# Guarding the reuse waits of the double-buffered x loads in the V-projection phase

A Trainium2 kernel in raw Bass, reviewed for correctness before it was run.

## The reference

~~~python
import numpy as np
import jax
import jax.numpy as jnp
def _softmax(x, axis=-1):
    return jax.nn.softmax(x, axis=axis)
def _gelu(x):
    return jax.nn.gelu(x, approximate=True)
def _silu(x):
    return jax.nn.silu(x)
def _sigmoid(x):
    return jax.nn.sigmoid(x)
def _layernorm(x, axis=-1, eps=1e-05):
    m = jnp.mean(x, axis=axis, keepdims=True)
    v = jnp.var(x, axis=axis, keepdims=True)
    return (x - m) / jnp.sqrt(v + eps)
def _scatter_add(tgt, idx, src, axis=0):
    return tgt.at[idx].add(src)
def _segment_sum(src, seg, n):
    return jax.ops.segment_sum(src, seg, n)
kernel_name = 'mk_adaln_ffn_d1_seqx_r2_156cc9'
def setup_inputs(seed: int=0):
    np.random.seed(seed)
    _w = jnp.asarray
    def _rec_inputs():
        import jax
        import jax.numpy as jnp
        _rk = jax.random.key(seed)
        x = -0.0003929 + 0.9999 * jax.random.normal(jax.random.fold_in(_rk, 1), (8, 512, 1024), jnp.float32)
        _lenS = 512 - jax.random.randint(jax.random.fold_in(_rk, 7), (8,), 0, max(1, 512 // 4) + 1, jnp.int32)
        _lenS2 = 512 - jax.random.randint(jax.random.fold_in(_rk, 8), (8,), 0, max(1, 512 // 4) + 1, jnp.int32)
        cond_1 = jax.random.uniform(jax.random.fold_in(_rk, 11), (8, 1), jnp.float32, 0.0, 1.37214)
        return (x, cond_1)
    x, cond_1 = _rec_inputs()
    def _L0_cond_setup():
        import jax, jax.numpy as jnp
        import numpy as np
        B, S, D_MODEL, NHEAD = (4, 1024, 1024, 16)
        HEAD_DIM = D_MODEL // NHEAD
        key = jax.random.key(seed)
        ks = jax.random.split(key, 6)
        scale = 1.0 / np.sqrt(D_MODEL)
        return {'hidden_states': jax.random.normal(ks[0], (B, S, D_MODEL), dtype=jnp.float32), 'attention_precision': jax.random.uniform(ks[1], (B, 1, 1), dtype=jnp.float32, minval=0.5, maxval=2.0), 'Wq': jax.random.normal(ks[2], (D_MODEL, D_MODEL), dtype=jnp.float32) * scale, 'Wk': jax.random.normal(ks[3], (D_MODEL, D_MODEL), dtype=jnp.float32) * scale, 'Wv': jax.random.normal(ks[4], (D_MODEL, D_MODEL), dtype=jnp.float32) * scale, 'Wo': jax.random.normal(ks[5], (D_MODEL, D_MODEL), dtype=jnp.float32) * scale}
    _L0_cond_all = _L0_cond_setup()
    _L0_cond_in = {k: v for k, v in _L0_cond_all.items() if k in ('Wq', 'Wk', 'Wv', 'Wo')}
    del _L0_cond_all
    def _L0_ffn_setup():
        import jax, jax.numpy as jnp
        import numpy as np
        EPS = 1e-05
        def _ternary_weight(w, eps=EPS):
            alpha = jnp.maximum(jnp.mean(jnp.abs(w)), eps)
            return jnp.clip(jnp.round(w / alpha), -1.0, 1.0) * alpha
        def _absmax_act(x, eps=EPS):
            scale = jnp.maximum(jnp.max(jnp.abs(x), axis=-1, keepdims=True), eps) / 127.0
            return jnp.clip(jnp.round(x / scale), -128.0, 127.0) * scale
        key = jax.random.key(seed)
        k1, k2, k3 = jax.random.split(key, 3)
        B, S, D_IN, D_OUT = (4, 4096, 1024, 1024)
        x = jax.random.normal(k1, (B, S, D_IN), dtype=jnp.float32)
        bound_w = 1.0 / np.sqrt(D_IN)
        weight = jax.random.uniform(k2, (D_OUT, D_IN), dtype=jnp.float32, minval=-bound_w, maxval=bound_w)
        bias = jax.random.uniform(k3, (D_OUT,), dtype=jnp.float32, minval=-bound_w, maxval=bound_w)
        return {'x': x, 'weight': weight, 'bias': bias}
    _L0_ffn_all = _L0_ffn_setup()
    _L0_ffn_in = {k: v for k, v in _L0_ffn_all.items() if k in ('weight', 'bias')}
    del _L0_ffn_all
    return {'x': x, 'cond_1': cond_1, 'L0_cond_Wq': _L0_cond_in['Wq'], 'L0_cond_Wk': _L0_cond_in['Wk'], 'L0_cond_Wv': _L0_cond_in['Wv'], 'L0_cond_Wo': _L0_cond_in['Wo'], 'L0_ffn_weight': _L0_ffn_in['weight'], 'L0_ffn_bias': _L0_ffn_in['bias']}
def reference(x, cond_1, L0_cond_Wq, L0_cond_Wk, L0_cond_Wv, L0_cond_Wo, L0_ffn_weight, L0_ffn_bias):
    import jax
    import jax.numpy as jnp
    def _L0_cond_ref(hidden_states, attention_precision, Wq, Wk, Wv, Wo):
        import jax, jax.numpy as jnp
        import numpy as np
        B, S, D_MODEL, NHEAD = (4, 1024, 1024, 16)
        HEAD_DIM = D_MODEL // NHEAD
        b, s, _ = hidden_states.shape
        def proj(x, W):
            y = jnp.einsum('bsd,ed->bse', x, W)
            return y.reshape(b, s, NHEAD, HEAD_DIM).transpose(0, 2, 1, 3)
        q = proj(hidden_states, Wq)
        k = proj(hidden_states, Wk)
        v = proj(hidden_states, Wv)
        beta = jnp.minimum(attention_precision, 4.0)[:, None]
        q = q * beta
        scores = jnp.einsum('bhqd,bhkd->bhqk', q, k) / np.sqrt(HEAD_DIM)
        causal = jnp.tril(jnp.ones((s, s), dtype=bool))
        scores = jnp.where(causal, scores, jnp.finfo(scores.dtype).min)
        attn = jax.nn.softmax(scores, axis=-1)
        out = jnp.einsum('bhqk,bhkd->bhqd', attn, v)
        out = out.transpose(0, 2, 1, 3).reshape(b, s, D_MODEL)
        return jnp.einsum('bsd,ed->bse', out, Wo)
    def _L0_ffn_ref(x, weight, bias):
        import jax, jax.numpy as jnp
        import numpy as np
        EPS = 1e-05
        def _ternary_weight(w, eps=EPS):
            alpha = jnp.maximum(jnp.mean(jnp.abs(w)), eps)
            return jnp.clip(jnp.round(w / alpha), -1.0, 1.0) * alpha
        def _absmax_act(x, eps=EPS):
            scale = jnp.maximum(jnp.max(jnp.abs(x), axis=-1, keepdims=True), eps) / 127.0
            return jnp.clip(jnp.round(x / scale), -128.0, 127.0) * scale
        q_w = _ternary_weight(weight).astype(x.dtype)
        q_x = _absmax_act(x)
        return jnp.einsum('bsi,oi->bso', q_x, q_w) + bias.astype(x.dtype)
    x = x + _L0_ffn_ref(_L0_cond_ref(x, cond_1[:, None, :], L0_cond_Wq, L0_cond_Wk, L0_cond_Wv, L0_cond_Wo), L0_ffn_weight, L0_ffn_bias)
    return x
_drawn_inputs = setup_inputs
def setup_inputs(seed=0):
    import zlib
    import numpy as np
    out = dict(_drawn_inputs(seed))
    spreads = {}
    factors = {'L0_ffn_bias': 3.095}
    for name, (base, spread) in spreads.items():
        noise = np.random.default_rng([zlib.crc32(name.encode()), seed]).standard_normal(out[name].shape)
        drawn = base * np.exp(spread * noise) if base else spread * noise
        out[name] = jnp.asarray(drawn.astype(out[name].dtype))
    for name, factor in factors.items():
        out[name] = (out[name] * factor).astype(out[name].dtype)
    return out
~~~

## The kernel before

This version deadlocked:

~~~text
DeadlockException: Deadlock detected!
simulate(): machine quiescent with 57 timeline(s) still parked — deadlock:
  core 0 I-13265: parked on SemWait { wait: SyncWait { sync_type: semaphore, id: 187, ant_name: Some("xv_hi_done"), wait_mode: sem_ge_imm, wait_value: Some(5), wait_reg: None }, receive_overhead_ns: 7 }
  core 0 I-13267: parked on DeviceAcquire { device: Engine { engine: DVE, component: WAIT_STAGE }, role: OTHER, parts: DeviceParts { mask: 65535, mode: 0 } }
  core 0 I-13269: parked on DeviceAcquire { device: Engine { engine: DVE, component: WAIT_STAGE }, role: OTHER, parts: DeviceParts { mask: 65535, mode: 0 } }
  core 0 I-13271: parked on DeviceAcquire { device: Engine { engine: DVE, component: WAIT_STAGE }, role: OTHER, parts: DeviceParts { mask: 65535, mode: 0 } }
  core 0 I-13273: parked on DeviceAcquire { device: Engine { engine: DVE, component: WAIT_STAGE }, role: OTHER, parts: DeviceParts { mask: 65535, mode: 0 } }
  core 0 I-13274: parked on DeviceAcquire { device: Engine { engine: DVE, component: WAIT_STAGE }, role: OTHER, parts: DeviceParts { mask: 65535, mode: 0 } }
  core 0 I-13276: parked on DeviceAcquire { device: Engine { engine: DVE, component: WAIT_STAGE }, role: OTHER, parts: DeviceParts { mask: 65535, mode: 0 } }
  core 0 I-13278: parked on DeviceAcquire { device: Engine { engine: DVE, component: WAIT_STAGE }, role: OTHER, parts: DeviceParts { mask: 65535, mode: 0 } }
[cut]
~~~

Parts that the change does not touch are left out, as marked.

~~~python
import concourse.bass as bass
from concourse import mybir
from contextlib import ExitStack
F32 = mybir.dt.float32
F32R = mybir.dt.float32r
BF16 = mybir.dt.bfloat16
ALU = mybir.AluOpType
ACT = mybir.ActivationFunctionType
AX = mybir.AxisListType
P = 128
B, S, D = 8, 512, 1024
DH = 64
KT = D // P
HG = 4
NG = D // DH // HG
EG = HG * DH
NBLK = HG // 2
QT = S // P
UNITS = HG * QT
STEPS = NG * B
MASKED = -3.0e38
EPS = 1e-5
MAGIC = 12582912.0
TILES = B * S // P
# ... lines 25 to 28 left out
def adaln_ffn_kernel(nc, x, xT, cond, wq, wk, wv, wo, wf, bias, out):
    oT = nc.dram_tensor("oT_scratch", (KT, P, B, S), F32, kind="Internal").ap()
    wf_scr = nc.dram_tensor("wf_scratch", (P, KT, D), BF16, kind="Internal").ap()
    v_scr = nc.dram_tensor("v_scratch", (B, QT, P, D), F32, kind="Internal").ap()
    x_scr = nc.dram_tensor("x_scratch", (B, 7, P, 2, 2, KT // 2 * P), F32, kind="Internal").ap()
    with ExitStack() as ctx:
        def sb(name, shape, dt, scope=ctx):
            return scope.enter_context(nc.sbuf_tensor(name, shape, dt))
        def sem(name):
            return ctx.enter_context(nc.semaphore(name))
# ... lines 39 to 51 left out
        HALF = D // 2
        CH = KT // 2
# ... lines 54 to 61 left out
        WS = 7 * 2 * CH * P
        XS = 7 * 2 * 2 * CH * P
# ... lines 64 to 95 left out
        PT_KEYS = 3 * P
        PT = 3 * PT_KEYS + S
# ... lines 98 to 107 left out
        proj_ps = [ctx.enter_context(nc.psum_tensor(f"proj_ps{i}", [P, S], F32)) for i in range(2)]
        s_ps = [ctx.enter_context(nc.psum_tensor(f"s_ps{i}", [P, S], F32)) for i in range(2)]
        wf_totals = s_ps[0][:, S - KT:S]
        t_ps = [ctx.enter_context(nc.psum_tensor(f"t_ps{i}", [P, S], F32)) for i in range(2)]
        o_ps = [ctx.enter_context(nc.psum_tensor(f"o_ps{i}", [P, S], F32)) for i in range(2)]
# ... lines 113 to 143 left out
        ORDER = [A11, A12, S2, S1, S3, S4, A22]
        PLACE_OF = {c: m for m, c in enumerate(ORDER)}
        M_P1, M_P2, M_P6, M_P5, M_P7, M_P3, M_P4 = range(7)
        ON_OTHER = (M_P2, M_P5, M_P3)
        K, Q = 0, 1
        EVAC = {(K, 0): 2, (Q, 0): 4, (K, 1): 6, (Q, 1): 8}
        NEV = 8
# ... lines 151 to 471 left out
            eng.tensor_tensor(o_lo[p], o_raw[p], o_hi[p].bitcast(F32), ALU.subtract).then_inc(o_lo_done, 1)
        def split_o(pool, t, p):
            o_high(pool, t, p)
            o_low_part(pool, t, p)
        def attention_out(pe, t, p, half, k):
            first = isinstance(t, int) and t < 2
            if half == 0 and k == 0:
                pe.wait_ge(o_lo_done, t + 1)
                if not first:
                    if due(count := t - 1):
                        pe.wait_ge(y_free, count)
                elif t == 0:
                    pe.wait_ge(copy_done, STEPS * 8)
                    pe.wait_ge(add_done, STEPS * 6)
                else:
                    pe.wait_ge(max_done, STEPS * UNITS)
            if first and t == 0 and half == 0:
                pe.wait_ge(wo_lo_done, k + 1)
            w = slice(half * HALF, (half + 1) * HALF)
            o = slice(k * P, (k + 1) * P)
            for i, (a, b) in enumerate(((o_lo, wo_hi), (o_hi, wo_lo), (o_hi, wo_hi))):
                mm = pe.matmul(y_ps[p][half][:, :], a[p][:, o], b[k][:, w],
                               start=(k == 0 and i == 0), stop=(k == KT - 1 and i == 2))
            if k == KT - 1:
                mm.then_inc(y_done, 1)
        def attention_out_half(pe, t, p, half):
            for k in range(KT):
                attention_out(pe, t, p, half, k)
        def quantise(dve, t, p):
            lo, sc, inv = 3 * p, 3 * p + 2, 6 + p
            for half in range(2):
                dve.wait_ge(y_done, 2 * t + half + 1)
                r = dve.tensor_reduce(stats[:, lo + half:lo + half + 1], y_ps[p][half][:, :],
                                      AX.X, ALU.max, apply_absolute_value=True)
            r.then_inc(q_chain, 1)
            n = t * 6
            dve.wait_ge(q_chain, n + 1)
            dve.tensor_tensor(stats[:, sc:sc + 1], stats[:, lo:lo + 1], stats[:, lo + 1:lo + 2], ALU.max)\
               .then_inc(q_chain, 1)
            dve.wait_ge(q_chain, n + 2)
            dve.tensor_scalar(stats[:, sc:sc + 1], stats[:, sc:sc + 1], EPS, 1.0 / 127.0, ALU.max, ALU.mult)\
               .then_inc(q_chain, 1)
            dve.wait_ge(q_chain, n + 3)
            dve.reciprocal(stats[:, inv:inv + 1], stats[:, sc:sc + 1]).then_inc(q_chain, 1)
            dve.wait_ge(q_chain, n + 4)
            for half in range(2):
                r = dve.tensor_scalar(y_int[:, half * HALF:(half + 1) * HALF], y_ps[p][half][:, :],
                                      stats[:, inv:inv + 1], MAGIC, ALU.mult, ALU.add)
            r.then_inc(y_free, 1)
            dve.wait_ge(y_free, t + 1)
            dve.tensor_scalar(y_int[:, :], y_int[:, :], MAGIC - 128.0, MAGIC + 127.0, ALU.max, ALU.min)\
               .then_inc(q_chain, 1)
            dve.wait_ge(q_chain, n + 5)
            if due(count := t - 1):
                dve.wait_ge(yt_done, count)
            dve.tensor_scalar(y_q[p], y_int[:, :], MAGIC, None, ALU.subtract).then_inc(yq_done, 1)
            dve.tensor_scalar(stats[:, sc:sc + 1], stats[:, sc:sc + 1], alpha[:, 0:1], None, ALU.mult)\
               .then_inc(q_chain, 1)
        def transpose_y(pe, t, p):
            pe.wait_ge(yq_done, t + 1)
            if isinstance(t, int) and t == 0:
                pe.wait_ge(pt_lo_done, STEPS * UNITS)
            else:
                if due(count := t):
                    pe.wait_ge(ytq_done, count)
            for k in range(KT):
                mm = pe.transpose(yt_ps[:, k * P:(k + 1) * P], y_q[p][:, k * P:(k + 1) * P], identb[:, :])
            mm.then_inc(yt_done, 1)
        def evac_yt(act, t, p):
            act.wait_ge(yt_done, t + 1)
            if due(count := t - 1):
                act.wait_ge(f_done, count)
            act.activation(yt_q[:, p, :, :].rearrange("p k q -> p (k q)"), yt_ps, ACT.Copy)\
               .then_inc(ytq_done, 1)
        def ternary(pe, t, p):
            pe.wait_ge(ytq_done, t + 1)
            if isinstance(t, int) and t == 0:
                for parity in range(2):
                    pe.wait_ge(o_sum_done[parity], STEPS * NBLK + 1)
                pe.wait_ge(wf_q_in, 16)
            else:
                if due(count := t):
                    pe.wait_ge(res_done, count)
            for half in range(2):
                w = slice(half * HALF, (half + 1) * HALF)
                for k in range(KT):
                    mm = pe.matmul(f_ps[half][:, :], yt_q[:, p, k, :], wf_q[:, k, w],
                                   start=(k == 0), stop=(k == KT - 1))
            mm.then_inc(f_done, 1)
        def load_tile(sp, t, p):
            if isinstance(t, int) and t < 2:
                sp.wait_ge(pv_done, STEPS * HG)
            else:
                if due(count := t - 1):
                    sp.wait_ge(x_bias_done, count)
            sp.dma_start(x_tile[:, p, :], x[bass.ds(t * P, P), :]).then_inc(x_tile_in[p], 16)
        def add_bias(pool, t, p):
            if isinstance(t, int) and t == 0:
                pool.wait_ge(bias_in, 16)
            if due(count := (t - p) * 8 + 16):
                pool.wait_ge(x_tile_in[p], count)
            if due(count := t - 1):
                pool.wait_ge(res_done, count)
            pool.tensor_tensor(x_bias[:, p, :], x_tile[:, p, :], bias_bc[:, :], ALU.add).then_inc(x_bias_done, 1)
        def finish(dve, t, p):
            dve.wait_ge(f_done, t + 1)
            dve.wait_ge(q_chain, t * 6 + 6)
            dve.wait_ge(x_bias_done, t + 1)
            if due(count := (t - p) * 8 + 1):
                dve.wait_ge(out_done[p], count)
            for half in range(2):
                w = slice(half * HALF, (half + 1) * HALF)
                r = dve.scalar_tensor_tensor(out=res[:, p, w], in0=f_ps[half][:, :],
                                             scalar=stats[:, 3 * p + 2:3 * p + 3], in1=x_bias[:, p, w],
                                             op0=ALU.mult, op1=ALU.add)
            r.then_inc(res_done, 1)
        def store(sp, t, p):
            sp.wait_ge(res_done, t + 1)
            sp.dma_start(out[bass.ds(t * P, P), :], res[:, p, :]).then_inc(out_done[p], 16)
        def pairs(eng, body, end=TILES // 2):
            with eng.Fori(1, end) as i:
                for p in range(2):
                    body(i * 2 + p, p)
        PAIRS = TILES // 2
        PLAIN = 2
        V_LAST = 7 * (PAIRS - PLAIN - 1)
        B11, B22, B21, T2, T1, T3, T4 = range(7)
        A21_PLAIN = S3
        B_PLAIN = [[[T2, T1], [T3, T4]], [[B11, B21], [B22, T2]]]
        V_PIECES = [(0, 1), (1, 2), (2, 4), (4, 6), (6, 8)]
        AGAIN = {9: 0, 11: 1}
        LOADS = []
        for n in range(PAIRS):
            LOADS.append((n, False))
            if n in AGAIN:
                LOADS.append((AGAIN[n], True))
        LOAD_OF = {e: i for i, e in enumerate(LOADS)}
        def parts_after(n, m):
            made = []
            if n in AGAIN:
                made.append(((AGAIN[n], True), m))
                if m >= 4:
                    made.append(((n + 1, False), m - 4))
                return made
            if n - 1 in AGAIN and m < 4:
                made.append(((n, False), m + 3))
            if n + 1 < PAIRS:
                made.append(((n + 1, False), m))
            return made
        SPLIT_COUNT = {}
        STORES = []
        for c in range(7):
            SPLIT_COUNT[(PLAIN, False), c] = 4 * PLAIN + c + 1
            STORES.append(((PLAIN, False), c))
        for n in range(PLAIN, PAIRS):
            for m in range(7):
                for e, c in parts_after(n, m):
                    SPLIT_COUNT[e, c] = 4 * PLAIN + len(STORES) + 1
                    STORES.append((e, c))
        STORE_COUNT = {k: 1 + sum(c == k[1] for _, c in STORES[:i]) for i, k in enumerate(STORES)}
        SUMMED = [e for e in LOADS if e[0] >= PLAIN or e[1]]
        xv_in = [sem(f"xv_in{i}") for i in range(2)]
        xv_first_in = [sem(f"xv_first_in{i}") for i in range(2)]
        wv_in = [sem(f"wv_in{i}") for i in range(len(V_PIECES))]
        wv_hi_done = sem("wv_hi_done")
        wv_lo_done = sem("wv_lo_done")
        wv_sum_done = sem("wv_sum_done")
        ws_hi_done = sem("ws_hi_done")
        ws_lo_done = {c: sem(f"ws{c}_lo_done") for c in (S4, S2, S1, S3)}
        xv_hi_done = sem("xv_hi_done")
        xv_lo_done = sem("xv_lo_done")
        xv_sum_done = sem("xv_sum_done")
        xv_stored = [sem(f"xv_stored{c}") for c in range(7)]
        v_half_done = sem("v_half_done")
        v_plain_done = sem("v_plain_done")
        v_plain_copied = sem("v_plain_copied")
        v_product_done = sem("v_product_done")
        v_copy_done = sem("v_copy_done")
        v_ur_done = sem("v_ur_done")
        v_sum_done = sem("v_sum_done")
        v_stored = [sem(f"v_stored{i}") for i in range(4)]
        def wv_view(c, part):
            return (wv_first if c < 4 else wv_last)[:, c % 4, part, :].rearrange("p (k e) -> p k e", e=HALF)
        def wv_quad(i, j):
            return wv_raw[:, j * CH:(j + 1) * CH, i * HALF:(i + 1) * HALF]
        def xv_quad(e, i, j):
            return xv_raw[:, LOAD_OF[e] % 2, i * CH:(i + 1) * CH, j * P:(j + 1) * P]
        def xv_part(c, part):
            return xv[:, c, part, :].rearrange("p (k s) -> p k s", s=P)
        V_TMP_A, V_TMP_U, V_TMP_R, V_TMP_P = range(4)
        bank_x, bank_w, bank_z = o_ps, t_ps[0], t_ps[1]
        V_RESULT = [(0, 0, V_TMP_A), (1, 1, V_TMP_R), (1, 0, V_TMP_U), (0, 1, V_TMP_P)]
        V_RESULT_PLAIN = [(0, 0, 0), (0, 1, 1), (1, 0, 2), (1, 1, 3)]
        PLAIN_BANKS = [s_ps + proj_ps, [bank_x[0], bank_w, bank_z, bank_x[1]]]
        def v_first(n):
            return 4 * (n - PLAIN)
        def load_xv(sp, i):
            if i >= len(LOADS):
                return
            n = LOADS[i][0]
            before = LOADS[i - 2]
            sp.wait_ge(xv_lo_done, SPLIT_COUNT[before, 6] if before in SUMMED else 4 * (before[0] + 1)) if i >= 2 else None
            if before in SUMMED:
                sp.wait_ge(xv_sum_done, 4 * SUMMED.index(before) + 4)
            t = n % 2 * 2 * P
            sp.dma_start(xv_raw[:, i % 2, :, :], xT[n // 2, :, :, t:t + 2 * P]).then_inc(xv_in[i % 2], 16)
        def load_xv_first(sp, i):
            ks = slice(i * CH, (i + 1) * CH)
            sp.dma_start(xv_raw[:, 0, ks, :], xT[0, :, ks, 0:2 * P]).then_inc(xv_first_in[i], 16)
        def load_wv(sp, i):
            for k in range(*V_PIECES[i]):
                sp.dma_start(wv_raw[:, k, :].rearrange("p (g e) -> p g e", e=EG), wv[:, :, k, :].rearrange("g p e -> p g e"))\
                  .then_inc(wv_in[i], 16)
        def store_v(sp, n, q):
            j, i, place = (V_RESULT_PLAIN if n < PLAIN else V_RESULT)[q]
            if n < PLAIN:
                sp.wait_ge(v_plain_copied, 4 * n + q + 1)
            else:
                sp.wait_ge(v_sum_done, v_first(n) + q + 1)
            sp.dma_start(v_scr[n // 2, n % 2 * 2 + j, :, i * HALF:(i + 1) * HALF], v_tmp[:, place, :])\
              .then_inc(v_stored[place], 16)
        def store_xv(sp, e, c):
            sp.wait_ge(xv_lo_done, SPLIT_COUNT[e, c])
            sp.dma_start(x_scr[e[0] // 2, c, :, e[0] % 2, :, :], xv[:, c, :, :].bitcast(F32)).then_inc(xv_stored[c], 16)
        def wv_split(eng, k, low):
            for i, c in enumerate((A11, A21_PLAIN) if k < CH else (A12, A22)):
                raw = wv_raw[:, k, i * HALF:(i + 1) * HALF]
                if low:
                    eng.wait_ge(wv_hi_done, 2 * k + i + 1)
                    eng.tensor_tensor(wv_view(c, 1)[:, k % CH, :], raw, wv_view(c, 0)[:, k % CH, :].bitcast(F32),
                                      ALU.subtract).then_inc(wv_lo_done, 1)
                else:
                    eng.activation(wv_view(c, 0)[:, k % CH, :], raw, ACT.Copy).then_inc(wv_hi_done, 1)
        WV_SUM_PLACE = {S1: (1, 1), S3: (1, 0), S2: (0, 0), S4: (0, 1)}
        WV_SUM_COUNT = {S1: 1, S3: 2, S2: 3, S4: 4}
        WS_HI_COUNT = {S4: 1, S2: 2, S1: 3, S3: 4}
        def wv_sums(dve):
            a11, a12, a21, a22 = wv_quad(0, 0), wv_quad(0, 1), wv_quad(1, 0), wv_quad(1, 1)
            dve.wait_ge(wv_lo_done, 2 * KT)
            dve.tensor_tensor(a22, a21, a22, ALU.add).then_inc(wv_sum_done, 1)
            dve.tensor_tensor(a21, a11, a21, ALU.subtract).then_inc(wv_sum_done, 1)
            dve.wait_ge(wv_sum_done, 2)
            dve.tensor_tensor(a11, a22, a11, ALU.subtract).then_inc(wv_sum_done, 1)
            dve.wait_ge(wv_sum_done, 3)
            dve.tensor_tensor(a12, a12, a11, ALU.subtract).then_inc(wv_sum_done, 1)
        def ws_high(act, c):
            act.wait_ge(wv_sum_done, WV_SUM_COUNT[c])
            if c == A21_PLAIN:
                act.wait_ge(v_plain_done, 4 * PLAIN)
            act.activation(wv_view(c, 0), wv_quad(*WV_SUM_PLACE[c]), ACT.Copy).then_inc(ws_hi_done, 1)
        def ws_low(eng, c):
            eng.wait_ge(ws_hi_done, WS_HI_COUNT[c])
            eng.tensor_tensor(wv_view(c, 1), wv_quad(*WV_SUM_PLACE[c]), wv_view(c, 0).bitcast(F32),
                              ALU.subtract).then_inc(ws_lo_done[c], 1)
        XV_PLACE = [(0, 0), (1, 1), (1, 0), (1, 1), (0, 0), (0, 1), (1, 0)]
        def xv_split_plain(eng, p, i, j, low):
            c = B_PLAIN[p][i][j]
            n = 4 * p + (2 * i + j if p == 0 else i + 2 * j)
            raw = xv_quad((p, False), i, j)
            if low:
                eng.wait_ge(xv_hi_done, n + 1)
                eng.tensor_tensor(xv_part(c, 1), raw, xv_part(c, 0).bitcast(F32), ALU.subtract).then_inc(xv_lo_done, 1)
                return
            if p == 0:
                eng.wait_ge(xv_first_in[i], 16)
            else:
                eng.wait_ge(xv_in[1], 16)
                if c == T2:
                    eng.wait_ge(v_half_done, 1)
            eng.activation(xv_part(c, 0), raw, ACT.Copy).then_inc(xv_hi_done, 1)
        def xv_split(eng, e, c, low, n=None):
            count = SPLIT_COUNT[e, c]
            raw = xv_quad(e, *XV_PLACE[c])
            if low:
                eng.wait_ge(xv_hi_done, count)
                eng.tensor_tensor(xv_part(c, 1), raw, xv_part(c, 0).bitcast(F32), ALU.subtract).then_inc(xv_lo_done, 1)
                return
            if c == 0:
                i = LOAD_OF[e]
                eng.wait_ge(xv_in[i % 2], (i + 1) // 2 * 16)
            if n is not None:
                eng.wait_ge(v_product_done, 7 * (n - PLAIN) + c + 1)
            elif c in (B11, B22):
                eng.wait_ge(v_plain_done, 6)
            elif c in (B21, T2):
                eng.wait_ge(v_plain_done, 4 * PLAIN)
            else:
                eng.wait_ge(v_plain_done, 4)
            if STORE_COUNT[e, c] > 1:
                eng.wait_ge(xv_stored[c], (STORE_COUNT[e, c] - 1) * 16)
            if c >= T2:
                eng.wait_ge(xv_sum_done, 4 * SUMMED.index(e) + {T1: 1, T3: 2, T2: 3, T4: 4}[c])
            eng.activation(xv_part(c, 0), raw, ACT.Copy).then_inc(xv_hi_done, 1)
        def xv_next(eng, n, m, low):
            for e, c in parts_after(n, m):
                used_by = n - 1 if e == (n, False) else n
                xv_split(eng, e, c, low, used_by)
        def xv_sums(pool, e):
            b11, b12, b21, b22 = xv_quad(e, 0, 0), xv_quad(e, 0, 1), xv_quad(e, 1, 0), xv_quad(e, 1, 1)
            done = 4 * SUMMED.index(e)
            pool.wait_ge(xv_lo_done, SPLIT_COUNT[e, B11])
            pool.tensor_tensor(b11, b12, b11, ALU.subtract).then_inc(xv_sum_done, 1)
            pool.tensor_tensor(b12, b22, b12, ALU.subtract).then_inc(xv_sum_done, 1)
            pool.wait_ge(xv_lo_done, SPLIT_COUNT[e, B22])
            pool.wait_ge(xv_sum_done, done + 2)
            pool.tensor_tensor(b22, b22, b11, ALU.subtract).then_inc(xv_sum_done, 1)
            pool.wait_ge(xv_lo_done, SPLIT_COUNT[e, B21])
            pool.wait_ge(xv_sum_done, done + 3)
            pool.tensor_tensor(b21, b21, b22, ALU.subtract).then_inc(xv_sum_done, 1)
        def v_plain_slice(pe, p, j, i, k):
            c, a = B_PLAIN[p][k // CH][j], (A11, A21_PLAIN, A12, A22)[2 * (k // CH) + i]
            ks = slice(k % CH * P, (k % CH + 1) * P)
            for m, (xp, wp) in enumerate(((1, 0), (0, 1), (0, 0))):
                mm = pe.matmul(PLAIN_BANKS[p][2 * j + i][:, :], xv[:, c, xp, ks], wv_view(a, wp)[:, k % CH, :],
                               start=(k == 0 and m == 0), stop=(k == KT - 1 and m == 2))
            return mm
        def v_plain(pe):
            for k in range(KT):
                pe.wait_ge(wv_lo_done, 2 * k + 2)
                if k % CH == 0:
                    pe.wait_ge(xv_lo_done, 2 * (k // CH) + 2)
                for j in range(2):
                    for i in range(2):
                        mm = v_plain_slice(pe, 0, j, i, k)
                        if k == KT - 1:
                            mm.then_inc(v_plain_done, 1)
                if k == CH - 1:
                    mm.then_inc(v_half_done, 1)
            for j in range(2):
                pe.wait_ge(xv_lo_done, 4 + 2 * j + 2)
                for i in range(2):
                    for k in range(KT):
                        mm = v_plain_slice(pe, 1, j, i, k)
                    mm.then_inc(v_plain_done, 1)
        def v_product(pe, n, c):
            done = v_first(n)
            pe.wait_ge(xv_lo_done, SPLIT_COUNT[(n, False), c])
            if n == PLAIN and c in ws_lo_done:
                pe.wait_ge(ws_lo_done[c], 1)
            if c == A11:
                bank = bank_x[n % 2]
                if n < PLAIN + 2:
                    pe.wait_ge(v_plain_copied, 4 + (1 if n % 2 == 0 else 4))
                else:
                    pe.wait_ge(v_sum_done, done - 4)
            elif c == S4:
                bank = bank_w
                if n == PLAIN:
                    pe.wait_ge(v_plain_copied, 4 + 2)
                else:
                    pe.wait_ge(v_sum_done, done - 1)
            elif c == A12:
                bank = bank_z
                if n == PLAIN:
                    pe.wait_ge(v_plain_copied, 4 + 3)
                else:
                    pe.wait_ge(v_copy_done, done)
            elif c == S2:
                bank = bank_x[n % 2]
                pe.wait_ge(v_copy_done, done + 1)
            elif c == S1:
                bank = bank_z
                pe.wait_ge(v_sum_done, done + 1)
            elif c == S3:
                bank = bank_x[n % 2]
                pe.wait_ge(v_copy_done, done + 2)
            else:
                bank = bank_z
                pe.wait_ge(v_copy_done, done + 3)
            for k in range(CH):
                ks = slice(k * P, (k + 1) * P)
                for m, (xp, wp) in enumerate(((1, 0), (0, 1), (0, 0))):
                    mm = pe.matmul(bank[:, :], xv[:, c, xp, ks], wv_view(c, wp)[:, k, :],
                                   start=(k == 0 and m == 0 and c not in (S2, S3)), stop=(k == CH - 1 and m == 2),
                                   skip_group_check=(c in (S2, S3)))
            mm.then_inc(v_product_done, 1)
        def v_plain_copy(act, n, q):
            act.wait_ge(v_plain_done, 4 * n + q + 1)
            if n >= 1:
                act.wait_ge(v_stored[q], 16 * n)
            act.activation(v_tmp[:, q, :], PLAIN_BANKS[n][q][:, :], ACT.Copy).then_inc(v_plain_copied, 1)
        def v_copy(act, n, which):
            c, bank = [(A11, bank_x[n % 2]), (S2, bank_x[n % 2]), (S1, bank_z), (A22, bank_z)][which]
            act.wait_ge(v_product_done, 7 * (n - PLAIN) + c + 1)
            act.wait_ge(v_stored[which], 16 * n)
            act.activation(v_tmp[:, which, :], bank[:, :], ACT.Copy).then_inc(v_copy_done, 1)
        def v_sum(dve, n, q):
            place = V_RESULT[q][2]
            if q == 0:
                bank = bank_z
                dve.wait_ge(v_product_done, 7 * (n - PLAIN) + A12 + 1)
                dve.wait_ge(v_copy_done, v_first(n) + 1)
            elif q == 1:
                bank = bank_x[n % 2]
                dve.wait_ge(v_product_done, 7 * (n - PLAIN) + S3 + 1)
                dve.wait_ge(v_ur_done, n - PLAIN + 1)
            elif q == 2:
                bank = bank_w
                dve.wait_ge(v_ur_done, n - PLAIN + 1)
            else:
                bank = bank_x[n % 2]
                dve.wait_ge(v_copy_done, v_first(n) + 4)
            dve.tensor_tensor(v_tmp[:, place, :], bank[:, :], v_tmp[:, place, :], ALU.add).then_inc(v_sum_done, 1)
        def v_ur(pool, n):
# ... lines 876 to 878 left out
        WF_ABS_FROM, WF_FROM = 3, 7
# ... lines 880 to 902 left out
        def wf_ternary(dve, k, part):
# ... lines 904 to 914 left out
            else:
                dve.wait_ge(wf_chain, 5 + 2 * k)
                dve.tensor_scalar(wf_out[k % 2], raw, -1.0, None, ALU.max).then_inc(wf_q_done, 1)
        def store_wf(sp, k):
            sp.wait_ge(wf_q_done, k + 1)
# ... lines 920 to 1109 left out
        def program(eng, step):
            def it(i):
                return i, i // B, i % B
            step(eng, None, None, it(0), it(1), late_for=0)
            step(eng, None, it(0), it(1), it(2))
            for g in range(NG):
                n = g * B
# ... lines 1117 to 1122 left out
            n = STEPS - 1
            step(eng, it(n - 2), it(n - 1), it(n), None, last=True)
            step(eng, it(n - 1), it(n), None, None, last=True)
            step(eng, it(n), None, None, None, last=True)
        def pe_step(pe, older, old, now, nxt, qk_for=None, late_for=None, last=False):
            def J(*parts_of):
                if now:
# ... lines 1130 to 1219 left out
            J(26, 27)
        def act_step(act, older, old, now, nxt, qk_for=None, late_for=None, last=False):
            def E(u):
                if u >= 13 and older:
# ... lines 1224 to 1242 left out
            def W(m):
                if qk_for is not None:
                    split_w(act, 2 * qk_for, m, False)
                if late_for is not None:
                    split_w(act, 2 * late_for + 1, m, False)
            def WO(k):
# ... lines 1249 to 1322 left out
            evacuate(now, Q, 0)
        def dve_step(dve, older, old, now, nxt, qk_for=None, late_for=None, last=False):
            def M(u):
                if u >= 14 and older:
# ... lines 1327 to 1350 left out
            def W(m):
                if qk_for is not None:
                    split_w(dve, 2 * qk_for, m, True)
                if late_for is not None:
                    split_w(dve, 2 * late_for + 1, m, True)
            def WO(k):
# ... lines 1357 to 1438 left out
            M(13)
        def pool_step(pool, older, old, now, nxt, qk_for=None, late_for=None, last=False):
            def N(u):
                if u >= 13 and older:
# ... lines 1443 to 1445 left out
            def SV(step, h):
                if step:
                    split_v(pool, step[0], h)
            if qk_for is not None:
                w_first_sums(pool, 2 * qk_for)
            if late_for is not None:
                w_first_sums(pool, 2 * late_for + 1)
            N(13)
# ... lines 1454 to 1456 left out
            N(0)
            if qk_for is not None:
                w_last_sums(pool, 2 * qk_for)
            if late_for is not None:
                w_last_sums(pool, 2 * late_for + 1)
            N(1)
# ... lines 1463 to 1480 left out
            if old and not now:
                split_o(pool, 2, 0)
        def sp_step(sp, older, old, now, nxt, qk_for=None, late_for=None, last=False):
            ending = old and not now
            if ending:
# ... lines 1486 to 1508 left out
            if nxt:
                load_xq(sp, nxt[0], nxt[2], M_P1)
                load_xq(sp, nxt[0], nxt[2], M_P2)
            if qk_for is not None:
                load_w(sp, 2 * qk_for + 1)
            if late_for is not None and late_for + 1 < NG:
                load_w(sp, 2 * late_for + 2)
            if nxt:
# ... lines 1517 to 1531 left out
        CONSTS = 2 + 3 + 3
# ... lines 1533 to 1618 left out
def kernel(x, cond_1, L0_cond_Wq, L0_cond_Wk, L0_cond_Wv, L0_cond_Wo, L0_ffn_weight, L0_ffn_bias):
# ... lines 1620 to 1635 left out
    args = [nc.dram_tensor(n, a.shape, F32, kind="ExternalInput").ap() for n, a in arrays.items()]
    out = nc.dram_tensor("out", (B * S, D), F32, kind="ExternalOutput").ap()
# ... lines 1638 to 1641 left out
~~~

## The change

`load_xv` fills one of two `xv_raw` slots with a 256-token slice of x, and before it reuses a slot it waits until the load two places earlier has been fully consumed. The change puts all of those waits under `if i >= 2`, so the first load into each slot starts at once. A load whose predecessor went through the seven-part path waits for that predecessor's last low-part split and its four in-place sums. A load whose predecessor was a plain pair waits only for that pair's four splits.

~~~diff
--- before.py
+++ after.py
@@ -668,12 +668,15 @@
         def load_xv(sp, i):
             if i >= len(LOADS):
                 return
             n = LOADS[i][0]
-            before = LOADS[i - 2]
-            sp.wait_ge(xv_lo_done, SPLIT_COUNT[before, 6] if before in SUMMED else 4 * (before[0] + 1)) if i >= 2 else None
-            if before in SUMMED:
-                sp.wait_ge(xv_sum_done, 4 * SUMMED.index(before) + 4)
+            if i >= 2:
+                ahead = LOADS[i - 2]
+                if ahead in SUMMED:
+                    sp.wait_ge(xv_lo_done, SPLIT_COUNT[ahead, 6])
+                    sp.wait_ge(xv_sum_done, 4 * SUMMED.index(ahead) + 4)
+                else:
+                    sp.wait_ge(xv_lo_done, 4 * (ahead[0] + 1))
             t = n % 2 * 2 * P
             sp.dma_start(xv_raw[:, i % 2, :, :], xT[n // 2, :, :, t:t + 2 * P]).then_inc(xv_in[i % 2], 16)
         def load_xv_first(sp, i):
             ks = slice(i * CH, (i + 1) * CH)
~~~

## The check

The check is the build for the chip, then a run in the instruction-level simulator with its race detector on. The run must end, and the outputs must be finite and agree with the reference within bounds. The ways it can end:

A. it passes
B. a data race: two accesses to the same memory (SBUF, PSUM or DRAM) that nothing orders, a PSUM bank conflict among them
C. a semaphore race: a wait that different increments can meet, or an increment or clear that is not ordered with a wait and can change what the wait sees
D. deadlock or hang: instructions wait on each other for ever, whether the build finds the cycle, the simulator stops, or the run times out
E. NaN or inf turns up in an output or on the way
F. wrong values: finite, but they differ from the reference by more than the check allows
G. a read of memory that was never written or still holds another tile's data, or an access out of bounds
H. the build refuses the kernel: no space, an operand or instruction that the hardware rules do not allow, or a check of the builder such as low-precision accumulation
I. the chip stops the program with an error

## The review, before the run

**The old stall.** For `i = 1`, `LOADS[i - 2]` is `LOADS[-1]`, the entry `(15, False)`. That entry is in `SUMMED` at index 15, so SP waited for `xv_sum_done >= 64` before any sum could run. Load 1 feeds `xv_in[1] >= 16` in `xv_split_plain`, which produces the fifth `xv_hi_done`. The report shows DVE parked on exactly that value. With the guard, load 1 has no wait, and slot 1 has no earlier user among the loads shown.

**Slot reuse.** `PAIRS` is 16 and `LOADS` has 18 entries, with `(0, True)` at 10 and `(1, True)` at 13.
- Loads 2 and 3 wait for `xv_lo_done` 4 and 8, the plain pairs' split totals.
- Later loads wait for part 6 of the entry two back and for sum `4*index + 4`. Each low waits for its high, so both raw readers are covered.
- For `i >= 2` the waits are the same as before.

**Load counts.** Entry 0 uses `xv_first_in`, so load 2 gives `xv_in[0]` its first 16, and `(i+1)//2*16` is 16. Load 3 needs 32, load 10 needs 80 and load 11 needs 96. All match the earlier loads of that parity.

**Repeated entries.**
- After n=9, `(0, True)` takes parts 0–6, and `(10, False)` takes parts 0–2 at m=4–6.
- At n=10, parts 3–6 of `(10, False)` come at m=0–3, with `used_by = 9`.
- Part 3 is ready before product (10,3) needs it.
- Load 12 waits on n=9's last split. Load 13 waits on n=10, m=3, and is needed at n=11. No cycle appears.
- `STORE_COUNT` makes each overwrite of `xv[:, c]` wait for the previous store of that part.

**In-place sums.** Each write to b11, b22 and b21 follows the low split of that quadrant. The dependent third and fourth sums wait on `xv_sum_done`. The T1/T3/T2/T4 high splits wait for sums 1/2/3/4, which match `XV_PLACE`.

**PSUM.**
- Pair 1's plain banks are freed by `v_plain_copied` 5, 6, 7 and 8 before products reuse them.
- For n≥4, `bank_x` waits for `v_sum_done` at `done - 4`, which covers all sums through pair n−2.
- `bank_w` waits for `done - 1`, the previous pair's q=2 sum.
- `bank_z` alternates through `v_copy_done` and `v_sum_done`.
- S2 and S3 accumulate onto `bank_x` without `start`, after the copies that read it. The Trainium skill's PSUM page says such matmuls add where the written bit is set. A11's first matmul set those bits.

**Output buffers.** `v_stored[which] >= 16*n` counts one store per place per pair, plain pairs included.

**Algebra.** The Winograd signs agree. T4 is B21−T2, and it is added rather than subtracted in q=3.

**Shapes and dtypes.** The changed lines alter only waits.

**Least trust.** The order in which SP and Pool call `load_xv`, `store_xv`, `store_v`, `xv_sums` and `v_ur` around n=9–12 is not shown.
- If Pool ran `(10, False)`'s sums before `v_ur(9)`, its fourth sum would wait for a DVE split at n=9, m=6.
- If DVE had placed `v_sum(9, 1)` ahead of that split, the two would lock.
- The old stall came before any of this, so that report says nothing about it.
- The first `x_scr` reads of batch 0 must also wait for stores made as late as n=11, and those waits are in omitted lines.

The visible counts already handle the repeats carefully, which makes a clean run the likeliest outcome.

A 0.64, B 0.08, C 0.04, D 0.14, E 0.01, F 0.05, G 0.02, H 0.01, I 0.01.

Forecast: A.

## The result

The version passed the check. It also gave the right result on a Trainium2 chip.

## Why

**What decided it.** The two versions differ only in `load_xv`, and for `i >= 2` the waits are the same before and after. Only the calls with `i < 2` changed. The earlier version deadlocked; this one ran to the end with correct values.

**The old cycle, in code order.** `LOADS` has 18 entries. For `i = 1` the old code read `LOADS[-1]`, which is `(15, False)`, index 15 of the 16 in `SUMMED`. The old line put `if i >= 2 else None` only on the `xv_lo_done` wait. The second wait stood alone and asked for `xv_sum_done` at 4*15 + 4 = 64.

That wait comes before the DMA that first raises `xv_in[1]`. Pair 1's high splits wait for `eng.wait_ge(xv_in[1], 16)`. Its first low split waits for `xv_hi_done` 5, the value in the report. Pool's first sum waits for `xv_lo_done` at `SPLIT_COUNT[(2, False), B11]`, which is 9, and pair 0 supplies only 4. So load 1 waited for the last of all sums, and the first sum needed load 1.

**Reuse of `xv_raw`.** Load 2 waits for `xv_lo_done` 4 and load 3 for 8, through `4 * (ahead[0] + 1)`. Later loads wait for part 6 of the entry two back and for that entry's fourth sum. A guard of `i > 2` would have let load 2 overwrite slot 0 with no wait in `load_xv` ordering it behind pair 0's splits. A guard of `i >= 1` would have brought `LOADS[-1]` back. Neither was run.

**Counts of `xv_in`.** `xv_split_plain` takes entry 0 through `xv_first_in`, so load 2 is expected to bring `xv_in[0]` to 16, and `(i + 1) // 2 * 16` gives 16. Load 11 is the sixth odd load and needs 96.

**Sums in place.** The sums write b11, b22 and b21 only after `xv_lo_done` has passed B11, B22 and B21. T1, T3, T2 and T4 wait for sums 1, 2, 3 and 4, which fits `XV_PLACE`. Without the B22 wait, T2 could be written into b22 while part B22 was still being split from it (not run).

**Repeated entries.** At n = 9 the parts of `(0, True)` replace those of pair 9, and parts 0 to 2 of `(10, False)` follow at m = 4 to 6. Each overwrite waits for the product that used the part, and `eng.wait_ge(xv_stored[c], (STORE_COUNT[e, c] - 1) * 16)` holds it until the earlier store has read it.

**PSUM.** S2 adds onto `bank_x` only after `v_copy_done` reaches `done + 1`, the copy of A11's product. S3 waits for `done + 2`. From n = 4, A11 waits for `done - 4`, the last sum of pair n − 2, which read the same bank. That wait is not the only cover: by the order in which `v_product_done` is counted, S1 of pair n − 1 comes earlier on PE and has already waited for `v_sum_done` one higher.

**Not settled.** The order in which SP and Pool call these helpers is in omitted lines, as are the waits of the `x_scr` readers. The pass shows that they do not lock or race in this run; no printed line proves it. The printed part of the report does not show SP's own parked wait, so its place in the cycle comes from the code.

## On a chip

The Trainium skill's "DMA: Bandwidth & Descriptors" says that two DMAs in flight on one semaphore can satisfy a wait before the first has fully landed. By the code, each `xv_in`, `xv_stored` and `v_stored` semaphore has one DMA in flight at a time, since each next transfer follows a wait on the previous one; for `v_stored[2]` this also rests on `v_ur`, whose lines are left out. The correct result reported from a Trainium2 chip agrees with that, for what was run there.

## The review in hindsight

The forecast was right. The deciding step was "For `i = 1`, `LOADS[i - 2]` is `LOADS[-1]`", worked out to 64 and matched with the fifth `xv_hi_done`. It was followed by the check that "For `i >= 2` the waits are the same as before". Together these show that the change removes the cycle and weakens no reuse wait.

There is one small inaccuracy and one inference put as a reading, and neither alters the argument. "Load 12 waits on n=9's last split" is off by one. `parts_after(9, 6)` appends `((0, True), 6)` before `((10, False), 2)`, so load 12 waits for count 73, and the last split of n = 9 is 74.

"The report shows DVE parked on exactly that value" reads an engine into a line that names none. The first printed line gives only the semaphore and the value; DVE appears in the lines after it, whose instructions wait for DVE's wait stage, so the inference is a fair one.

The doubt over call order around n = 9 to 12 was fair, because those calls are in omitted lines.

## What to carry to other kernels

When a buffer-reuse wait is computed from an earlier entry of a Python list, work out the first trips by hand: a negative index within the list's length does not fail, it picks an entry from the end and can ask for a count that is reached only when all the work is done. Check that the first-trip guard covers every wait built on that entry. After such a guard is moved, compare the waits of all later trips with the old ones, so that removing the deadlock does not also remove the protection of a slot still in use.
